# A change to a kernel

A Trainium2 kernel in raw Bass. Each change is traced through the code before it is run; then its result is given, and at the end why.

## The inputs

From the reference program:

~~~python
kernel_name = 'mk_gnn_preln_d1_gnn_r32_c66ab1'
~~~

The reference program's inputs, by name, type and shape:

~~~text
x: float32 [3125, 128]
src: int32 [53125]
dst: int32 [53125]
edge_attr_10: float32 [53125, 10]
edge_attr_4: float32 [53125, 4]
node_vec1: float32 [3125, 1]
L0_gnn_W_sc0: float32 [32, 32]
L0_gnn_W_sc1: float32 [32, 32]
L0_gnn_W_l10: float32 [32, 32]
L0_gnn_W_l11: float32 [32, 32]
L0_gnn_W_l20: float32 [64, 32]
L0_gnn_W_l21: float32 [64, 32]
L0_gnn_W_fc1: float32 [10, 100]
L0_gnn_W_fc2: float32 [100, 128]
~~~

## The kernel

This version passes the check below. Parts that the changes do not touch are left out, as marked.

~~~python
import math
from contextlib import ExitStack
import concourse.bass as bass
from concourse import mybir
P = 128
NODES, FEAT, MUL = 3125, 128, 32
EDGES, BASIS, HID = 53125, 10, 100
BASIS_ROWS = 32
GROUP = 4
CHUNKS = -(-NODES // P)
NP = CHUNKS * P
TQ = 4
QE = TQ * P
QUADS = -(-EDGES // QE)
BODY = 8
SLOTS = 8
EARLY = 4
TURNS = QUADS // BODY
TILES = QUADS * TQ
LEAD = 3
SLOTS_C = CHUNKS + LEAD
FLUSH_AT = (3, 5)
PAIRS = SLOTS_C // 2
FIRST_PAIR = LEAD // 2
WIN = 42
NK = 4
AHEAD = 7
AGG_CUTS = (0, 27, 53, 79, 91, 99)
LN_EPS = 1e-5
STD_AT = 4
HOT_CUTS = (0, 5, 9, 13, 17, 21, 25)
HOTS = len(HOT_CUTS) - 1
SEL_PARTS = (range(0, 2), range(2, 3), range(3, TQ))
LAST_ORDER = (TQ - 1,) + tuple(range(TQ - 1))
HOT_MAX = max(b - a for a, b in zip(HOT_CUTS, HOT_CUTS[1:]))
WARM = 12
WARM_END = 1
FILL = 4
ROUND_UP = 0.51
assert GROUP * BASIS_ROWS == P and BODY == 2 * GROUP and BASIS <= BASIS_ROWS
assert QUADS % BODY == 0 and SLOTS == BODY and EARLY < AHEAD < SLOTS
assert SLOTS_C == 2 * PAIRS and PAIRS > TURNS
assert HOT_CUTS[-1] == CHUNKS and HOTS < BODY - 1
C_SELF = math.sin(math.pi / 8) / math.sqrt(MUL)
C_AGG = (math.cos(math.pi / 8) / math.sqrt(2 * MUL) / math.sqrt(16.0)
         / math.sqrt(HID) / math.sqrt(MUL))
C_DOT = C_AGG / math.sqrt(3.0)
C_FC1 = 1.0 / math.sqrt(BASIS)
LOADS = [(0, 4), (4, 8), (12, 13)]
BATCHES = [(0, 4), (4, 4), (8, 4), (12, 4), (16, 9)]
LOAD_OF = [next(i for i, (c, m) in enumerate(LOADS) if c <= b < c + m) for b, _ in BATCHES]
GROUPS = [(c, min(4, CHUNKS - c)) for c in range(0, CHUNKS, 4)]
COLS = CHUNKS + EARLY * TQ
COL_BATCHES = BATCHES + [(CHUNKS + q * TQ, TQ) for q in range(EARLY)]
COL_GROUPS = GROUPS + [(CHUNKS + q * TQ, TQ) for q in range(EARLY)]
assert (len(GROUPS) - 2) % 3 == 2
BATCH_OF = [next(i for i, (b, m) in enumerate(COL_BATCHES) if b <= c < b + m) for c, _ in COL_GROUPS]
W_IN, W_SELF, W_AGG, W_DOT = 0, 128, 256, 384
W_COLS = W_DOT + 3 * 64
C_IDENT, C_NODE_W = 0, 128
C_FIRST = C_NODE_W + W_SELF
C_IOTA = C_NODE_W + W_COLS
C_DUE = C_IOTA + WIN
C_ATTR = C_DUE + QUADS
C_FC2 = C_ATTR + SLOTS_C
C_NODE = C_FC2 + P
C_COLS = C_NODE + CHUNKS
def edge_conv_program(nc, x, consts, fc1_w, src_idx, src_rows, dst_tiles, dst_quads,
                      edge_at, lengths, y_table, out):
    f32, i32 = mybir.dt.float32, mybir.dt.int32
    ALU = mybir.AluOpType
    ACT = mybir.ActivationFunctionType
    AX = mybir.AxisListType
    ctx = ExitStack()
    with ctx:
        def sb(name, shape, dt=f32):
            return ctx.enter_context(nc.sbuf_tensor(name, shape, dt))
        def pb(name):
            return ctx.enter_context(nc.psum_tensor(name, [P, 512], f32))
        def sem(name):
            return ctx.enter_context(nc.semaphore(name))
        out_sb = sb("out_sb", [P, SLOTS_C, FEAT])
        x_sb = out_sb[:, LEAD:, :]
        c_sb = sb("c_sb", [P, C_COLS])
        w_sb = c_sb[:, C_NODE_W:C_NODE_W + W_COLS]
        attr_all = c_sb[:, C_ATTR:C_ATTR + SLOTS_C]
# ... lines 87 to 99 left out
        h_all = sb("h_all", [P, SLOTS_C, P])
        h_t = h_all[:, LEAD:, :]
        self_scale = sb("self_scale", [P, SLOTS_C])
        h_stage = sb("h_stage", [P, 2, P])
# ... lines 104 to 106 left out
        ones = sb("ones", [P, P])
        fc1_sb = sb("fc1_sb", [P, P])
        len_sb = sb("len_sb", [P, 2, QE])
        idx_sb = sb("idx_sb", [P, TILES + AHEAD * TQ], i32)
# ... lines 111 to 113 left out
        ea_sb = sb("ea_sb", [P, TILES + TQ, NK])
        dq_sb = sb("dq_sb", [QUADS, QE], i32)
        q_min = sb("q_min", [QUADS, 1])
        q_max = sb("q_max", [QUADS, 1])
        q_span = sb("q_span", [QUADS, 1])
        diag = sb("diag", [QUADS, 2, QUADS])
        base_row = sb("base_row", [1, 1 + QUADS], i32)
        span_top = sb("span_top", [P, 1])
        rounds_sb = sb("rounds_sb", [P, 1], i32)
        slack = sb("slack", [P, QUADS])
        slack_min = sb("slack_min", [P, 1])
        one_round = sb("one_round", [P, 1])
        complete = sb("complete", [P, 1])
        again = sb("again", [P, 1], i32)
        h_sb = sb("h_sb", [P, 2, QE])
        y_src = sb("y_src", [P, SLOTS, TQ, FEAT + 1])
        prod = sb("prod", [P, 2, TQ, 2, FEAT])
        sel = sb("sel", [P, 2, TQ, NK, WIN])
        agg = sb("agg", [P, NK, SLOTS_C * P])
        blank = sb("blank", [P, 1, 1])
        stage_sb = sb("stage_sb", [P, NK, 2, P])
        edge_ps = [pb(f"edge_ps{i}") for i in range(GROUP)]
        agg_ps = [pb(f"agg_ps{i}") for i in range(2)]
        win_ps = pb("win_ps")
        flush_ps = pb("flush_ps")
        last_ps = [flush_ps, edge_ps[2]]
        rows_ps = win_ps[:, 0:FEAT]
        iota_ps = [a[:, NK * WIN:(NK + 1) * WIN] for a in agg_ps]
        xt_ps, y_ps = edge_ps[0:2], edge_ps[2:4] + agg_ps
        s_x = [sem(f"s_x{i}") for i in range(len(LOADS))]
        s_first = sem("s_first")
        s_const = sem("s_const")
        s_fc = sem("s_fc")
        s_idx = sem("s_idx")
        s_dst = sem("s_dst")
        s_dq = sem("s_dq")
        s_ea_first = sem("s_ea_first")
        s_ea = sem("s_ea")
        s_len = [sem(f"s_len{h}") for h in range(2)]
        s_src = sem("s_src")
        s_ones = sem("s_ones")
        s_zero = sem("s_zero")
        s_chain = sem("s_chain")
        s_diag = sem("s_diag")
        s_win = sem("s_win")
        s_rounds = sem("s_rounds")
        s_mean = sem("s_mean")
        s_var = sem("s_var")
        s_std = sem("s_std")
        s_warm = sem("s_warm")
        s_xn = sem("s_xn")
        s_xt = sem("s_xt")
        s_ht = sem("s_ht")
        s_y = sem("s_y")
        s_ysb = sem("s_ysb")
        s_early = sem("s_early")
        s_table = sem("s_table")
        s_once = sem("s_once")
        skipped = sem("skipped")
        s_wscaled = sem("s_wscaled")
        s_iota = sem("s_iota")
        idx_staged = sem("idx_staged")
        y_free = sem("y_free")
        quads_begun = sem("quads_begun")
        gathered = [sem(f"gathered{j}") for j in range(SLOTS - 1)]
        tile_gathered = [sem(f"tile_gathered{t}") for t in range(TQ - 1)]
        tile_done = sem("tile_done")
        fc1_done = sem("fc1_done")
        silu_done = sem("silu_done")
        fc2_done = sem("fc2_done")
        sel_done = sem("sel_done")
        prod_a_done = sem("prod_a_done")
        prod_b_done = sem("prod_b_done")
        agg_done = sem("agg_done")
        src_begun = sem("src_begun")
# ... lines 189 to 197 left out
        staged = sem("staged")
        waits_met = sem("waits_met")
        cleared = sem("cleared")
        mapped = sem("mapped")
        flushed = sem("flushed")
        s_out = sem("s_out")
        landed = sem("landed")
        ident = c_sb[:, C_IDENT:C_IDENT + P]
# ... lines 206 to 208 left out
        def columns(chunks, c, n):
            if c < CHUNKS:
                return chunks[:, c:c + n, :]
            return y_early[:, c - CHUNKS:c - CHUNKS + n, 0:FEAT]
        y_rows = y_table.rearrange("(c p) f -> p c f", p=P)
        out_rows = out.rearrange("(c p) f -> p c f", p=P)
        def last_pairs(pair):
            return nc.s_assert_within(
                pair, FIRST_PAIR, PAIRS - 1,
                skip_runtime_bounds_check_because="the loop over them ends at PAIRS")
        def clear_agg(engine, part):
            cuts = [c * P // 4 for c in AGG_CUTS] + [SLOTS_C * P]
            where = agg[:, :, cuts[part]:cuts[part + 1]]
            if engine is not nc.scalar:
                engine.memset(where, 0.0).then_inc(s_zero, 1)
            else:
                engine.memzero(where).then_inc(s_zero, 1)
        block = ctx.enter_context(nc.Block())
        @block.sync
        def _(sp):
            def load_x(i):
                c, n = LOADS[i]
                sp.dma_start(x_sb[:, c:c + n, :], x_rows[:, c:c + n, :]).then_inc(s_x[i], 16)
            def load_lengths(half, turn):
                cols = bass.ds((turn * 2 + half) * QE, QE)
                sp.dma_start(len_sb[:, half, :], lengths[:, cols]).then_inc(s_len[half], 16)
            sp.sem_inc(s_out, 16)
            sp.dma_start(idx_sb[:, :], src_idx).then_inc(s_idx, 16)
            load_x(0)
            sp.dma_start(c_sb[:, 0:C_FIRST], consts[:, 0:C_FIRST]).then_inc(s_first, 16)
            load_x(1)
            load_x(2)
            sp.dma_start(c_sb[:, C_FIRST:], consts[:, C_FIRST:]).then_inc(s_const, 16)
            sp.dma_start(dq_sb[:, :], dst_quads).then_inc(s_dq, 16)
            sp.dma_start(dst_sb[:, :], dst_tiles).then_inc(s_dst, 16)
            sp.dma_start(src_sb[:, :], src_rows[:, 0:P]).then_inc(s_src, 16)
            sp.dma_start(fc1_sb[:, :], fc1_w).then_inc(s_fc, 16)
            for half in range(2):
                load_lengths(half, 0)
            sp.dma_start(ea_sb[:, TILES:, :], edge_at[:, TILES:, :]).then_inc(s_ea_first, 16)
            for g, (c, n) in enumerate(GROUPS):
                sp.wait_ge(s_ysb, g + 1)
                sp.dma_start(y_rows[:, c:c + n, :], y_sb[:, c:c + n, :]).then_inc(s_table, 16)
            sp.wait_ge(s_table, 16 * len(GROUPS))
            sp.dma_start(ea_sb[:, 0:TILES, :], edge_at[:, 0:TILES, :]).then_inc(s_ea, 16)
            sp.wait_ge(s_again, 1)
            rounds = nc.sync.value_load(rounds_sb[0:1, 0:1], min_val=1, max_val=NP)
            first = nc.sync.value_load(again[0:1, 0:1], min_val=FIRST_PAIR, max_val=TURNS)
            with nc.sync.Fori(0, rounds) as r:
                with nc.sync.Fori(0, TURNS) as b:
                    turn = r * TURNS + b
                    for half in range(2):
                        sp.wait_ge(fc1_done, turn * BODY + GROUP * (half + 1))
                        load_lengths(half, b + 1)
                    sp.wait_ge(hot_apart, turn * HOTS + HOTS)
                    sp.sem_inc(src_begun, 1)
                    sp.dma_start(src_sb[:, :], src_rows[:, bass.ds((b + 1) * P, P)]).then_inc(s_src, 16)
                    sp.wait_ge(flushed, turn * 2 + 4)
                    sp.wait_ge(s_out, turn * 16 + 16)
                    sp.dma_start(out_rows[:, bass.ds(b * 2, 2), :],
                                 out_sb[:, bass.ds(b * 2, 2), :]).then_inc(s_out, 16)
            stores = rounds * TURNS + 1
            sp.wait_ge(s_out, stores * 16)
            sp.sem_inc(landed, 1)
            with nc.sync.Fori(0, PAIRS - first) as k:
                c = last_pairs(first + k) * 2
                for half in range(2):
                    sp.wait_ge(flushed, (rounds * TURNS + k) * 2 + 3 + half)
                    sp.dma_start(out_rows[:, bass.ds(c + half, 1), :],
                                 out_sb[:, bass.ds(c + half, 1), :]).then_inc(s_out, 16)
                sp.wait_ge(s_out, stores * 16 + k * 32 + 32)
                sp.sem_inc(landed, 1)
        @block.gpsimd
        def _(pool):
            nc.gpsimd.memset(blank[:, :, :], 0.0).then_inc(s_blank, 1)
            clear_agg(nc.gpsimd, 0)
            pool.wait_ge(s_idx, 16)
            for q in range(EARLY):
                for t in range(TQ):
                    pool.indirect_dma_start(
                        y_src[:, q, t, :], None, x[:, :],
                        bass.IndirectOffsetOnAxis(idx_sb[:, q * TQ + t:q * TQ + t + 1], 0),
                    ).then_inc(gathered[q], 16)
            def gather(j, step):
                pool.wait_ge(idx_staged, step + 1)
                pool.wait_ge(y_free, step + 1)
                pool.sem_inc(quads_begun, 1)
                slot = (j + EARLY) % SLOTS
                for t in range(TQ if slot < SLOTS - 1 else TQ - 1):
                    pool.indirect_dma_start(
                        y_src[:, slot, t, 0:FEAT], None, y_table[:, :],
                        bass.IndirectOffsetOnAxis(idx_now[:, slot, t:t + 1], 0),
                    ).then_inc(gathered[slot] if slot < SLOTS - 1 else tile_gathered[t], 16)
            pool.wait_ge(s_rounds, 1)
            rounds = nc.gpsimd.value_load(rounds_sb[0:1, 0:1], min_val=1, max_val=NP)
            pool.wait_ge(s_table, 16 * len(GROUPS))
            with nc.gpsimd.Fori(1, rounds * TURNS) as b:
                for j in range(BODY):
                    gather(j, b * BODY + j)
            for j in range(BODY - EARLY):
                gather(j, rounds * QUADS + j)
        @block.scalar
        def _(act):
            nc.scalar.preload_act_table(ACT.Sqrt)
            clear_agg(nc.scalar, 2)
            def stage(q_col, slot):
                nc.scalar.copy(idx_now[:, slot, :], idx_sb[:, q_col]).then_inc(idx_staged, 1)
            act.wait_ge(s_idx, 16)
# ... lines 317 to 319 left out
            def centre(g):
                c, n = COL_GROUPS[g]
                act.wait_ge(s_mean, BATCH_OF[g] + 1)
                for k in range(c, c + n):
                    nc.scalar.activation(columns(xn, k, 1), columns(x_sb, k, 1), ACT.Identity,
                                         bias=m_neg[:, k:k + 1], scale=2.0).then_inc(s_xn, 1)
            def relu(g):
                c, n = COL_GROUPS[g]
                act.wait_ge(s_xt, g + 1)
                nc.scalar.activation(columns(h_t, c, n),
                                     xt_ps[g % 2][:, 0:n * P].rearrange("p (n f) -> p n f", f=P),
                                     ACT.Relu).then_inc(s_ht, 1)
            def deviations(c, n, count):
                act.wait_ge(s_var, count)
                nc.scalar.activation(std[:, c:c + n], var[:, c:c + n], ACT.Sqrt).then_inc(s_std, 1)
            def one_hot(g, n):
                act.wait_ge(hot_read, n + 1)
                act.sem_inc(hot_begun, 1)
                lo, hi = HOT_CUTS[g], HOT_CUTS[g + 1]
                for c in range(lo, hi):
                    last = nc.scalar.activation(hot[:, g % 2, (c - lo) * P:(c - lo + 1) * P], src_sb[:, :],
                                                ACT.Abs, bias=node_neg[:, c:c + 1], scale=1.0)
                last.then_inc(hot_apart, 1)
                act.wait_ge(hot_apart, n + 1)
                both = hot[:, g % 2, 0:(hi - lo) * P]
                nc.scalar.activation(both, both, ACT.Relu, bias=1.0, scale=-1.0).then_inc(hot_made, 1)
# ... lines 346 to 365 left out
            def silu(j):
                nc.scalar.activation(h_sb[:, j % 2, :], edge_ps[j % GROUP][:, :], ACT.Silu,
                                     scale=C_FC1).then_inc(silu_done, 1)
            act.wait_ge(fc1_done, GROUP)
            silu(0)
            silu(1)
            def mapped_rows(turn):
                act.wait_ge(hot_read, turn * HOTS + HOTS + 2)
                nc.scalar.copy(y_src[:, SLOTS - 1, TQ - 1, 0:FEAT], rows_ps).then_inc(rows_mapped, 1)
            act.wait_ge(s_rounds, 1)
            rounds = nc.scalar.value_load(rounds_sb[0:1, 0:1], min_val=1, max_val=NP)
            with nc.scalar.Fori(0, rounds) as r:
                with nc.scalar.Fori(0, TURNS) as b:
                    for j in range(BODY):
                        step = r * QUADS + b * BODY + j
                        act.wait_ge(y_free, step + BODY + AHEAD + 1 - EARLY)
                        stage(bass.ds((b * BODY + j + AHEAD) * TQ, TQ), (j + AHEAD) % SLOTS)
                        if j % 2 == 0:
                            act.wait_ge(fc1_done, step + 4)
                        act.wait_ge(fc2_done, step + 2)
                        silu(j + 2)
                        turn = r * TURNS + b
# ... lines 388 to 391 left out
                        if j == BODY - 1:
                            act.wait_ge(s_src, turn * 16 + 32)
                            act.sem_inc(hot_begun, 1)
                            one_hot(0, turn * HOTS + HOTS)
        @block.vector
        def _(dve):
            links = [0]
            def link(ins):
                links[0] += 1
                ins.then_inc(s_chain, 1)
                dve.wait_ge(s_chain, links[0])
            def statistics(i):
                c, n = COL_BATCHES[i]
                if c < CHUNKS:
                    dve.wait_ge(s_x[LOAD_OF[i]], 16)
                else:
                    dve.wait_ge(gathered[(c - CHUNKS) // TQ], 16 * TQ)
                for k in range(c, c + n):
                    last = nc.vector.bn_stats(stats[:, k, :], columns(x_sb, k, 1).rearrange("p o f -> p (o f)"))
                link(last)
                nc.vector.scalar_tensor_tensor(m_neg[:, c:c + n], stats[:, c:c + n, 1], -1.0,
                                               stats[:, c:c + n, 4], ALU.mult,
                                               ALU.subtract).then_inc(s_mean, 1)
            def variances(c, n):
                cs = slice(c, c + n)
                m0, v0, m1, v1 = (stats[:, cs, k] for k in (1, 2, 4, 5))
                nc.vector.tensor_tensor(v_sum[:, cs], v0, v1, ALU.add)
                link(nc.vector.tensor_tensor(m_diff[:, cs], m0, m1, ALU.subtract))
                nc.vector.tensor_scalar(v_sum[:, cs], v_sum[:, cs], 1.0 / FEAT, LN_EPS, ALU.mult, ALU.add)
                link(nc.vector.scalar_tensor_tensor(m_sq[:, cs], m_diff[:, cs], 0.25, m_diff[:, cs],
                                                    ALU.mult, ALU.mult))
                nc.vector.tensor_tensor(var[:, cs], m_sq[:, cs], v_sum[:, cs], ALU.add).then_inc(s_var, 1)
            def scales(c, n, attr_of, count):
                cs = slice(c, c + n)
                dve.wait_ge(s_std, count)
                link(nc.vector.reciprocal(rstd[:, cs], std[:, cs]))
                link(nc.vector.scalar_tensor_tensor(y_scale[:, cs], rstd[:, cs], 0.5, attr_of,
                                                    ALU.mult, ALU.mult))
            def table(g):
                c, n = COL_GROUPS[g]
                dve.wait_ge(s_y, g + 1)
                nc.vector.tensor_tensor(
                    columns(y_sb, c, n), y_ps[g % 4][:, 0:n * P].rearrange("p (c f) -> p c f", f=FEAT),
                    y_scale[:, c:c + n].unsqueeze(2).to_broadcast([P, n, FEAT]), ALU.mult).then_inc(s_ysb, 1)
            nc.vector.memset(ones[:, :], 1.0).then_inc(s_ones, 1)
            clear_agg(nc.vector, 1)
# ... lines 438 to 440 left out
            for i in range(nb):
                statistics(i)
                if i == 0:
                    nc.vector.memset(out_sb[:, 0:LEAD, :], 0.0).then_inc(s_blank, 1)
                    nc.vector.memset(h_all[:, 0:LEAD, :], 0.0).then_inc(s_blank, 1)
                    nc.vector.memset(self_scale[:, 0:LEAD], 0.0).then_inc(s_blank, 1)
                    clear_agg(nc.vector, 3)
# ... lines 448 to 451 left out
            nc.vector.tensor_scalar(w_sb[:, W_SELF:W_AGG], w_sb[:, W_SELF:W_AGG], C_SELF, None,
                                    ALU.mult).then_inc(s_wscaled, 1)
            dve.wait_ge(s_dq, 16)
            nc.vector.tensor_reduce(q_min[:, :], dq_sb[:, :], AX.X, ALU.min)
# ... lines 456 to 474 left out
            nc.vector.tensor_scalar(rounds_sb[:, :], span_top[:, :], 1.0 / WIN, ROUND_UP,
                                    ALU.mult, ALU.add).then_inc(s_rounds, 1)
            nc.vector.tensor_scalar(one_round[:, :], span_top[:, :], float(WIN), float(TURNS - FIRST_PAIR),
                                    ALU.is_lt, ALU.mult)
# ... lines 479 to 481 left out
            nc.vector.tensor_scalar(again[:, :], complete[:, :], float(FIRST_PAIR), None,
                                    ALU.add).then_inc(s_again, 1)
            statistics(nb + 2)
            dve.wait_ge(s_dst, 16)
# ... lines 486 to 500 left out
            def build_sel(col, i, places, part=range(TQ)):
                for t in part:
                    last = nc.vector.scalar_tensor_tensor(
                        sel[:, i, t, :, :],
                        places.unsqueeze(1).to_broadcast([P, NK, WIN]),
                        dst_rel[:, bass.ds(col + t, 1)],
                        ea_sb[:, bass.ds(col + t, 1), :].rearrange("p o k -> p (o k)").unsqueeze(2)
                        .to_broadcast([P, NK, WIN]),
                        ALU.is_equal, ALU.mult)
                if part[-1] == TQ - 1:
                    last.then_inc(sel_done, 1)
            dve.wait_ge(s_ea_first, 16)
            build_sel(TILES, 0, iota)
            nc.vector.tensor_copy(self_scale[:, LEAD:], y_scale[:, 0:CHUNKS]).then_inc(s_blank, 1)
            scales(CHUNKS, EARLY * TQ, y_early[:, :, FEAT], 2)
            dve.wait_ge(s_rounds, 1)
            dve.wait_ge(s_again, 1)
            rounds = nc.vector.value_load(rounds_sb[0:1, 0:1], min_val=1, max_val=NP)
            def early_rows(g):
                c, n = COL_GROUPS[g]
                dve.wait_ge(s_y, g + 1)
                nc.vector.tensor_tensor(
                    columns(y_sb, c, n), y_ps[g % 4][:, 0:n * P].rearrange("p (c f) -> p c f", f=FEAT),
                    y_scale[:, c:c + n].unsqueeze(2).to_broadcast([P, n, FEAT]), ALU.mult).then_inc(s_early, 1)
            for g in range(ng, len(COL_GROUPS)):
                early_rows(g)
            dve.wait_ge(s_early, EARLY)
            nc.vector.memset(agg_ps[1][:, 0:NK * WIN], 0.0).then_inc(agg_done, 1)
            for places in iota_ps:
                last = nc.vector.tensor_copy(places, iota)
            last.then_inc(s_iota, 1)
            dve.wait_ge(s_zero, 6)
            dve.wait_ge(s_ea, 16)
            dve.wait_ge(s_iota, 1)
            def add_sums(base, i, step):
                dve.wait_ge(agg_done, step + 1)
                dve.wait_ge(summed, step + 1)
                here = agg[:, :, bass.ds(base, WIN)]
                nc.vector.tensor_tensor(
                    here, here, agg_ps[i][:, 0:NK * WIN].rearrange("p (k n) -> p k n", k=NK),
                    ALU.add).then_inc(summed, 1)
            def load_base(quad):
                return nc.vector.value_load(base_row[0:1, bass.ds(quad, 1)],
                                            min_val=0, max_val=SLOTS_C * P - WIN)
            def stage(c, half, n, adds):
                dve.wait_ge(mapped, n)
                dve.wait_ge(summed, adds)
                dve.sem_inc(waits_met, 1)
                nc.vector.tensor_copy(h_stage[:, half, :], h_all[:, bass.ds(c, 1), :].rearrange("p o f -> p (o f)"))
                nc.vector.tensor_copy(stage_sb[:, :, half, :],
                                      agg[:, :, bass.ds(c * P, P)]).then_inc(staged, 1)
            def clear(c, n):
                dve.wait_ge(staged, n)
                dve.sem_inc(waits_met, 1)
                nc.vector.tensor_copy(agg[:, :, bass.ds(c * P, P)],
                                      blank[:, :, :].to_broadcast([P, NK, P])).then_inc(cleared, 1)
            def to_output(c, ps, n, turn):
                dve.wait_ge(mapped, n + 2)
                dve.wait_ge(flushed, n + 1)
                dve.wait_ge(s_out, turn * 16 + 16)
                rows = out_sb[:, bass.ds(c, 1), :].rearrange("p o f -> p (o f)")
                nc.vector.scalar_tensor_tensor(
                    rows, ps[:, P:2 * P], self_scale[:, bass.ds(c, 1)], rows,
                    ALU.mult, ALU.add).then_inc(skipped, 1)
                dve.wait_ge(skipped, n)
                nc.vector.scalar_tensor_tensor(
                    rows, ps[:, 0:P], attr_all[:, bass.ds(c, 1)], rows,
                    ALU.mult, ALU.add).then_inc(flushed, 1)
            dve.sem_inc(mapped, 2)
            dve.sem_inc(flushed, 2)
            dve.wait_ge(s_blank, 5)
            with nc.vector.Fori(0, rounds) as r:
                dve.wait_ge(sel_done, r * QUADS + 1)
                nc.vector.tensor_scalar(dst_rel[:, :], dst_rel[:, :], float(WIN), None,
                                        ALU.subtract).then_inc(moved, 1)
                nc.vector.tensor_copy(base_row[:, 0:1], base_row[:, QUADS:]).then_inc(moved, 1)
                dve.wait_ge(moved, r * 3 + 2)
                nc.vector.tensor_scalar(base_row[:, 1:], base_row[:, 1:], float(WIN), float(SLOTS_C * P - WIN),
                                        ALU.add, ALU.min).then_inc(moved, 1)
                dve.wait_ge(moved, r * 3 + 3)
                dve.sem_inc(waits_met, 1)
                with nc.vector.Fori(0, TURNS) as b:
                    turn = r * TURNS + b
                    for j in range(BODY):
                        i = j % 2
                        quad = b * BODY + j
                        step = r * QUADS + quad
                        if j == 0:
                            base = load_base(quad)
                            last_base = load_base(QUADS)
                            first = nc.vector.value_load(again[0:1, 0:1], min_val=FIRST_PAIR, max_val=TURNS)
                        if j < BODY - 1:
                            dve.wait_ge(fc2_done, step + 2)
                            dve.wait_ge(gathered[j], turn * (16 * TQ) + 16 * TQ)
                            w = edge_ps[j % GROUP][:, :].rearrange("p (t k u) -> p t k u", t=TQ, k=4)
                            y = y_src[:, j, :, 0:FEAT].rearrange("p t (k u) -> p t k u", k=4)
                            pr = prod[:, i, :, :, :].rearrange("p t a (k u) -> p t a k u", k=4)
                            nc.vector.tensor_tensor(
                                pr[:, :, :, 0, :], w[:, :, 0:2, :],
                                y[:, :, 0:1, :].to_broadcast([P, TQ, 2, MUL]), ALU.mult)
                            nc.vector.tensor_tensor(
                                pr[:, :, 0, 1:4, :], w[:, :, 2:3, :].to_broadcast([P, TQ, 3, MUL]),
                                y[:, :, 1:4, :], ALU.mult).then_inc(prod_a_done, 1)
                            nc.vector.tensor_tensor(
                                pr[:, :, 1, 1:4, :], w[:, :, 3:4, :].to_broadcast([P, TQ, 3, MUL]),
                                y[:, :, 1:4, :], ALU.mult).then_inc(prod_b_done, 1)
                            next_base = load_base(quad + 1)
                            for k, at in enumerate(FLUSH_AT):
                                if j == at + 1:
                                    dve.wait_ge(cleared, turn * 2 + k + 1)
                            add_sums(base, 1 - i, step)
                            base = next_base
                            dve.wait_ge(prod_b_done, step + 1)
                            dve.sem_inc(y_free, 1)
                        else:
                            dve.wait_ge(fc2_done, step + 2)
                            for n, t in enumerate(LAST_ORDER):
                                if n == 0:
                                    dve.wait_ge(rows_mapped, turn + 2)
                                else:
                                    dve.wait_ge(tile_gathered[t], turn * 16 + 16)
                                w = edge_ps[j % GROUP][:, t * P:(t + 1) * P].rearrange("p (k u) -> p k u", k=4)
                                y = y_src[:, j, t, 0:FEAT].rearrange("p (k u) -> p k u", k=4)
                                pr = prod[:, i, t, :, :].rearrange("p a (k u) -> p a k u", k=4)
                                nc.vector.tensor_tensor(
                                    pr[:, :, 0, :], w[:, 0:2, :], y[:, 0:1, :].to_broadcast([P, 2, MUL]), ALU.mult)
                                first_half = nc.vector.tensor_tensor(
                                    pr[:, 0, 1:4, :], w[:, 2:3, :].to_broadcast([P, 3, MUL]), y[:, 1:4, :], ALU.mult)
                                second_half = nc.vector.tensor_tensor(
                                    pr[:, 1, 1:4, :], w[:, 3:4, :].to_broadcast([P, 3, MUL]), y[:, 1:4, :], ALU.mult)
                                if n < TQ - 1:
                                    second_half.then_inc(tile_done, 1)
                                if n == 0:
                                    add_sums(base, 1 - i, step)
                                if n < TQ - 1:
                                    build_sel((quad + 1) * TQ, 0, iota_ps[1 - i], SEL_PARTS[n])
                            first_half.then_inc(prod_a_done, 1)
                            second_half.then_inc(prod_b_done, 1)
                            dve.wait_ge(prod_b_done, step + 1)
                            dve.sem_inc(y_free, 1)
                        if j < BODY - 1:
                            build_sel((quad + 1) * TQ, (j + 1) % 2, iota_ps[1 - i])
                        for k, at in enumerate(FLUSH_AT):
                            n = turn * 2 + k + 1
                            if j == at:
                                stage(b * 2 + k, k, n, step + 2)
                                clear(b * 2 + k, n)
                            if j == at + 2:
                                to_output(b * 2 + k, flush_ps, n, turn)
                nc.vector.memset(self_scale[:, 0:2 * TURNS], 0.0).then_inc(s_once, 1)
                dve.wait_ge(s_once, r + 1)
            add_sums(last_base, (QUADS - 1) % 2, rounds * QUADS)
            with nc.vector.Fori(0, PAIRS - first) as k:
                n = (rounds * TURNS + k) * 2 + 1
                c = last_pairs(first + k) * 2
                for half in range(2):
                    stage(c + half, half, n + half, rounds * QUADS + 2)
                for half in range(2):
                    to_output(c + half, last_ps[half], n + half, rounds * TURNS)
        @block.tensor
        def _(pe):
            pe.sem_inc(fc2_done, 1)
            pe.sem_inc(hot_read, 2)
            pe.sem_inc(rows_mapped, 1)
            pe.wait_ge(s_ones, 1)
            for _ in range(WARM):
                last = nc.tensor.matmul(win_ps[:, 0:P], ones[:, :], ones[:, :], start=True, stop=True)
            last.then_inc(s_warm, 1)
            pe.wait_ge(s_first, 16)
            ng = len(COL_GROUPS)
            def transposes(g):
                c, n = COL_GROUPS[g]
                if g >= 2:
                    pe.wait_ge(s_ht, g - 1)
                for k in range(n):
                    pe.wait_ge(s_xn, c + k + 1)
                    last = nc.tensor.transpose(xt_ps[g % 2][:, k * P:(k + 1) * P],
                                               columns(xn, c + k, 1).rearrange("p o f -> p (o f)"), ident)
                last.then_inc(s_xt, 1)
            def maps(g):
                c, n = COL_GROUPS[g]
                pe.wait_ge(s_ht, g + 1)
                if g >= 4:
                    pe.wait_ge(s_ysb, g - 3)
                for k in range(n):
                    last = nc.tensor.matmul(y_ps[g % 4][:, k * P:(k + 1) * P],
                                            columns(h_t, c + k, 1).rearrange("p o f -> p (o f)"),
                                            w_sb[:, W_IN:W_IN + P], start=True, stop=True)
                last.then_inc(s_y, 1)
            for g in range(len(GROUPS)):
# ... lines 691 to 694 left out
            def windows():
                pe.wait_ge(s_diag, 1)
                pe.wait_ge(s_warm, 1)
                nc.tensor.matmul(win_ps[:, 0:2 * QUADS], ones[0:QUADS, :],
                                 diag[:, :, :].rearrange("q a n -> q (a n)"),
                                 start=True, stop=True).then_inc(s_win, 1)
            def fill():
                for _ in range(FILL):
                    nc.tensor.matmul(flush_ps[:, 0:P], ones[:, :], ones[:, :], start=True, stop=True)
            fill()
            transposes(len(GROUPS))
# ... lines 706 to 713 left out
            def fc1(half, pair):
                for q in (2 * pair, 2 * pair + 1):
                    rows = slice(q * BASIS_ROWS, (q + 1) * BASIS_ROWS)
                    nc.tensor.matmul(edge_ps[q][:, :], fc1_sb[rows, :], len_sb[rows, half, :],
                                     start=True, stop=True).then_inc(fc1_done, 1)
            def fc2(j):
                for t in range(TQ):
                    last = nc.tensor.matmul(edge_ps[j % GROUP][:, t * P:(t + 1) * P],
                                            h_sb[:, j % 2, t * P:(t + 1) * P], fc2_sb[:, :], start=True, stop=True)
                last.then_inc(fc2_done, 1)
            pe.wait_ge(s_rounds, 1)
            pe.wait_ge(s_again, 1)
            rounds = nc.tensor.value_load(rounds_sb[0:1, 0:1], min_val=1, max_val=NP)
            first = nc.tensor.value_load(again[0:1, 0:1], min_val=FIRST_PAIR, max_val=TURNS)
            pe.wait_ge(s_fc, 16)
            pe.wait_ge(s_len[0], 16)
            pe.wait_ge(s_ht, ng)
            pe.wait_ge(s_early, EARLY - 1)
            fc1(0, 0)
            fc1(0, 1)
            pe.wait_ge(s_wscaled, 2)
            pe.wait_ge(s_blank, 4)
            pe.wait_ge(s_early, EARLY)
            pe.wait_ge(silu_done, 1)
            fc2(0)
            def linear(half, n, ps, read):
                pe.wait_ge(staged, n)
                pe.wait_ge(flushed, read)
                nc.tensor.matmul(ps[:, P:2 * P], h_stage[:, half, :],
                                 w_sb[:, W_SELF:W_SELF + P], start=True, stop=True)
                o = ps[:, 0:P]
                nc.tensor.matmul(o, stage_sb[:, 0, half, :], w_sb[:, W_AGG:W_AGG + P], start=True, stop=False)
                for d in range(3):
                    cols = o.rearrange("p (k u) -> p k u", k=4)[:, 0:d + 2:d + 1, :]
                    wd = w_sb[:, W_DOT + 64 * d:W_DOT + 64 * (d + 1)].rearrange("p (k u) -> p k u", k=2)
                    last = nc.tensor.matmul(cols, stage_sb[:, 1 + d, half, :], wd, start=False, stop=(d == 2))
                last.then_inc(mapped, 1)
            def map_rows(g, turn):
                pe.wait_ge(hot_made, turn * HOTS + g + 1)
                if g == 0:
                    pe.wait_ge(rows_mapped, turn + 1)
                lo, hi = HOT_CUTS[g], HOT_CUTS[g + 1]
                for c in range(lo, hi):
                    last = nc.tensor.matmul(rows_ps, hot[:, g % 2, (c - lo) * P:(c - lo + 1) * P], y_sb[:, c, :],
                                            start=(c == 0), stop=(c == CHUNKS - 1))
                last.then_inc(hot_read, 1)
            with nc.tensor.Fori(0, rounds) as r:
                with nc.tensor.Fori(0, TURNS) as b:
                    for j in range(BODY):
                        i = j % 2
                        step = r * QUADS + b * BODY + j
                        if j < HOTS:
                            map_rows(j, r * TURNS + b)
                        pe.wait_ge(silu_done, step + 2)
                        fc2(j + 1)
                        pe.wait_ge(sel_done, step + 1)
                        if j < BODY - 1:
                            pe.wait_ge(prod_a_done, step + 1)
                            for t in range(TQ):
                                nc.tensor.matmul(agg_ps[i][:, 0:WIN], prod[:, i, t, 0, :], sel[:, i, t, 0, :],
                                                 start=(t == 0), stop=(t == TQ - 1))
                            pe.wait_ge(prod_b_done, step + 1)
                            for t in range(TQ):
                                last = nc.tensor.matmul(agg_ps[i][:, WIN:NK * WIN], prod[:, i, t, 1, :],
                                                        sel[:, i, t, 1:NK, :].rearrange("p k n -> p (k n)"),
                                                        start=(t == 0), stop=(t == TQ - 1))
                        else:
                            turn = r * TURNS + b
                            for n, t in enumerate(LAST_ORDER):
                                if n < TQ - 1:
                                    pe.wait_ge(tile_done, turn * (TQ - 1) + n + 1)
                                else:
                                    pe.wait_ge(prod_b_done, step + 1)
                                nc.tensor.matmul(agg_ps[i][:, 0:WIN], prod[:, i, t, 0, :], sel[:, i, t, 0, :],
                                                 start=(n == 0), stop=(n == TQ - 1), skip_group_check=True)
                                last = nc.tensor.matmul(agg_ps[i][:, WIN:NK * WIN], prod[:, i, t, 1, :],
                                                        sel[:, i, t, 1:NK, :].rearrange("p k n -> p (k n)"),
                                                        start=False, stop=(n == TQ - 1), skip_group_check=True)
                        last.then_inc(agg_done, 1)
                        if j % 2 == 1:
                            half = 1 - j // GROUP
                            if j % GROUP == 1:
                                pe.wait_ge(s_len[half], (r * TURNS + b) * 16 + 32 - 16 * half)
                            fc1(half, j // 2 % 2)
                        for k, at in enumerate(FLUSH_AT):
                            if j == at + 1:
                                n = (r * TURNS + b) * 2 + k + 1
                                linear(k, n, flush_ps, n + 1)
            for _ in range(WARM_END):
                last = nc.tensor.matmul(edge_ps[3][:, :], ones[:, :], y_sb[:, 0:4, :].rearrange("p c f -> p (c f)"),
                                        start=True, stop=True)
            last.then_inc(s_warm, 1)
            with nc.tensor.Fori(0, PAIRS - first) as k:
                for half in range(2):
                    n = (rounds * TURNS + k) * 2 + half + 1
                    linear(half, n, last_ps[half], n + 1 - half)
def kernel(x, src, dst, edge_attr_10, edge_attr_4, node_vec1, L0_gnn_W_sc0, L0_gnn_W_sc1,
           L0_gnn_W_l10, L0_gnn_W_l11, L0_gnn_W_l20, L0_gnn_W_l21, L0_gnn_W_fc1, L0_gnn_W_fc2):
    import numpy as np
    import concourse.bacc as bacc
    from concourse.bass_utils import run_bass_kernel_spmd
    f = np.float32
    def by_direction(a):
        v = a[:, MUL:].reshape(-1, MUL, 3).transpose(0, 2, 1).reshape(-1, 3 * MUL)
        return np.concatenate([a[:, :MUL], v], axis=1)
    def padded(a, rows):
        o = np.zeros((rows,) + a.shape[1:], a.dtype)
        o[:a.shape[0]] = a
        return o
    def blocks(w0, w1):
        o = np.zeros((FEAT, FEAT), f)
        for k, w in enumerate((w0, w1, w1, w1)):
            o[k * MUL:(k + 1) * MUL, k * MUL:(k + 1) * MUL] = w
        return o
    x, src, dst = np.asarray(x), np.asarray(src), np.asarray(dst)
    ea, lens = np.asarray(edge_attr_4), np.asarray(edge_attr_10)
    w20, w21 = np.asarray(L0_gnn_W_l20), np.asarray(L0_gnn_W_l21)
    E = QUADS * QE
    consts = np.zeros((P, C_COLS), f)
    node_w = consts[:, C_NODE_W:C_NODE_W + W_COLS]
    node_w[:, W_IN:W_IN + P] = blocks(L0_gnn_W_l10, L0_gnn_W_l11)
    node_w[:, W_SELF:W_SELF + P] = blocks(L0_gnn_W_sc0, L0_gnn_W_sc1)
    node_w[:, W_AGG:W_AGG + P] = blocks(w20[:MUL], w21[MUL:])
    for d in range(3):
# ... lines 838 to 845 left out
    for turn in range(TURNS):
        for k, at in enumerate(FLUSH_AT):
            consts[:, C_DUE + turn * BODY + at:C_DUE + QUADS] = max(0, (turn * 2 + k + 1 - LEAD) * P)
    fc1_w = np.zeros((GROUP, BASIS_ROWS, P), f)
    fc1_w[:, :BASIS, :HID] = L0_gnn_W_fc1
    def tiles(a, extra):
        t = a.reshape((TILES, P) + a.shape[1:])
        t = t.transpose((1, 0) + tuple(range(2, t.ndim)))
        return np.concatenate([t, t[:, :extra]], axis=1)
# ... lines 855 to 874 left out
    args = [nc.dram_tensor(k, a.shape, mybir.dt.from_np(a.dtype), kind="ExternalInput").ap()
            for k, a in arrays.items()]
    y_table = nc.dram_tensor("y_table", (NP, FEAT), mybir.dt.float32, kind="Internal").ap()
    out = nc.dram_tensor("out_dram", (SLOTS_C * P, FEAT), mybir.dt.float32, kind="ExternalOutput").ap()
# ... lines 879 to 883 left out
~~~

## The check

Each version is built for the chip and then run in the instruction-level simulator with its race detector on. The run must end, and the outputs must be finite and agree with the reference within bounds. A version can fail by a data race, a semaphore race, a deadlock, NaN or inf, wrong values, a read of memory that it has not written, or a refusal by the build. The simulator fills memory that was never written with NaN and refuses most reads of bytes that still belong to an earlier tile. The race detector takes semaphore waits and drains, with what follows from them, as order. Queue order serves between TensorE's matmuls and transposes, except in the row-tile case below; on another engine it does not order a compute instruction's write after an earlier compute instruction's read, whatever the distance. It also counts as data races, when nothing orders them, two engines on one PSUM bank and 32-partition quadrant, reads included; two matmuls from different row tiles of one tiling mode into one bank and quadrant; and two Pool instructions in which different Q7 cores both read or both write the same 16 partitions, the cores being counted from each operand's start partition. A wait on an engine's compute instruction covers its earlier compute instructions. Most reads of SBUF or PSUM bytes last written under another tensor's name are refused, padding included.

## Change 1, to the kernel above

~~~diff
--- before.py
+++ after.py
@@ -19,7 +19,7 @@
 TILES = QUADS * TQ
 LEAD = 3
 SLOTS_C = CHUNKS + LEAD
-FLUSH_AT = (3, 5)
+FLUSH_AT = (1, 4)
 PAIRS = SLOTS_C // 2
 FIRST_PAIR = LEAD // 2
 WIN = 42
@@ -170,6 +170,8 @@
         s_table = sem("s_table")
         s_once = sem("s_once")
         skipped = sem("skipped")
+        self_staged = sem("self_staged")
+        self_mapped = sem("self_mapped")
         s_wscaled = sem("s_wscaled")
         s_iota = sem("s_iota")
         idx_staged = sem("idx_staged")
@@ -242,13 +244,13 @@
             sp.dma_start(dq_sb[:, :], dst_quads).then_inc(s_dq, 16)
             sp.dma_start(dst_sb[:, :], dst_tiles).then_inc(s_dst, 16)
             sp.dma_start(src_sb[:, :], src_rows[:, 0:P]).then_inc(s_src, 16)
-            sp.dma_start(fc1_sb[:, :], fc1_w).then_inc(s_fc, 16)
-            for half in range(2):
-                load_lengths(half, 0)
             sp.dma_start(ea_sb[:, TILES:, :], edge_at[:, TILES:, :]).then_inc(s_ea_first, 16)
             for g, (c, n) in enumerate(GROUPS):
                 sp.wait_ge(s_ysb, g + 1)
                 sp.dma_start(y_rows[:, c:c + n, :], y_sb[:, c:c + n, :]).then_inc(s_table, 16)
+            sp.dma_start(fc1_sb[:, :], fc1_w).then_inc(s_fc, 16)
+            for half in range(2):
+                load_lengths(half, 0)
             sp.wait_ge(s_table, 16 * len(GROUPS))
             sp.dma_start(ea_sb[:, 0:TILES, :], edge_at[:, 0:TILES, :]).then_inc(s_ea, 16)
             sp.wait_ge(s_again, 1)
@@ -542,11 +544,14 @@
             def load_base(quad):
                 return nc.vector.value_load(base_row[0:1, bass.ds(quad, 1)],
                                             min_val=0, max_val=SLOTS_C * P - WIN)
-            def stage(c, half, n, adds):
+            def stage_self(c, half, n):
                 dve.wait_ge(mapped, n)
+                dve.sem_inc(waits_met, 1)
+                nc.vector.tensor_copy(h_stage[:, half, :],
+                                      h_all[:, bass.ds(c, 1), :].rearrange("p o f -> p (o f)")).then_inc(self_staged, 1)
+            def stage_sums(c, half, n, adds):
                 dve.wait_ge(summed, adds)
                 dve.sem_inc(waits_met, 1)
-                nc.vector.tensor_copy(h_stage[:, half, :], h_all[:, bass.ds(c, 1), :].rearrange("p o f -> p (o f)"))
                 nc.vector.tensor_copy(stage_sb[:, :, half, :],
                                       agg[:, :, bass.ds(c * P, P)]).then_inc(staged, 1)
             def clear(c, n):
@@ -554,18 +559,22 @@
                 dve.sem_inc(waits_met, 1)
                 nc.vector.tensor_copy(agg[:, :, bass.ds(c * P, P)],
                                       blank[:, :, :].to_broadcast([P, NK, P])).then_inc(cleared, 1)
-            def to_output(c, ps, n, turn):
+            def rows_of(c):
+                return out_sb[:, bass.ds(c, 1), :].rearrange("p o f -> p (o f)")
+            def skip(c, ps, n, turn):
+                dve.wait_ge(self_mapped, n)
+                dve.wait_ge(s_out, turn * 16 + 16)
+                nc.vector.scalar_tensor_tensor(
+                    rows_of(c), ps, self_scale[:, bass.ds(c, 1)], rows_of(c),
+                    ALU.mult, ALU.add).then_inc(skipped, 1)
+            def to_output(c, ps, n):
                 dve.wait_ge(mapped, n + 2)
                 dve.wait_ge(flushed, n + 1)
-                dve.wait_ge(s_out, turn * 16 + 16)
-                rows = out_sb[:, bass.ds(c, 1), :].rearrange("p o f -> p (o f)")
-                nc.vector.scalar_tensor_tensor(
-                    rows, ps[:, P:2 * P], self_scale[:, bass.ds(c, 1)], rows,
-                    ALU.mult, ALU.add).then_inc(skipped, 1)
                 dve.wait_ge(skipped, n)
                 nc.vector.scalar_tensor_tensor(
-                    rows, ps[:, 0:P], attr_all[:, bass.ds(c, 1)], rows,
+                    rows_of(c), ps[:, 0:P], attr_all[:, bass.ds(c, 1)], rows_of(c),
                     ALU.mult, ALU.add).then_inc(flushed, 1)
+            dve.sem_inc(s_once, 1)
             dve.sem_inc(mapped, 2)
             dve.sem_inc(flushed, 2)
             dve.wait_ge(s_blank, 5)
@@ -578,6 +587,8 @@
                 nc.vector.tensor_scalar(base_row[:, 1:], base_row[:, 1:], float(WIN), float(SLOTS_C * P - WIN),
                                         ALU.add, ALU.min).then_inc(moved, 1)
                 dve.wait_ge(moved, r * 3 + 3)
+                dve.wait_ge(s_once, r + 1)
+                dve.sem_inc(waits_met, 1)
                 dve.sem_inc(waits_met, 1)
                 with nc.vector.Fori(0, TURNS) as b:
                     turn = r * TURNS + b
@@ -643,20 +654,28 @@
                         for k, at in enumerate(FLUSH_AT):
                             n = turn * 2 + k + 1
                             if j == at:
-                                stage(b * 2 + k, k, n, step + 2)
+                                stage_self(b * 2 + k, k, n)
+                                stage_sums(b * 2 + k, k, n, step + 2)
                                 clear(b * 2 + k, n)
                             if j == at + 2:
-                                to_output(b * 2 + k, flush_ps, n, turn)
+                                dve.wait_ge(mapped, n + 2)
+                                skip(b * 2 + k, flush_ps[:, P:2 * P], n, turn)
+                                to_output(b * 2 + k, flush_ps, n)
                 nc.vector.memset(self_scale[:, 0:2 * TURNS], 0.0).then_inc(s_once, 1)
-                dve.wait_ge(s_once, r + 1)
             add_sums(last_base, (QUADS - 1) % 2, rounds * QUADS)
+            dve.wait_ge(s_once, rounds + 1)
+            dve.sem_inc(waits_met, 1)
             with nc.vector.Fori(0, PAIRS - first) as k:
                 n = (rounds * TURNS + k) * 2 + 1
                 c = last_pairs(first + k) * 2
                 for half in range(2):
-                    stage(c + half, half, n + half, rounds * QUADS + 2)
+                    stage_self(c + half, half, n + half)
                 for half in range(2):
-                    to_output(c + half, last_ps[half], n + half, rounds * TURNS)
+                    stage_sums(c + half, half, n + half, rounds * QUADS + 2)
+                for half in range(2):
+                    skip(c + half, edge_ps[half][:, 0:P], n + half, rounds * TURNS)
+                for half in range(2):
+                    to_output(c + half, last_ps[half], n + half)
         @block.tensor
         def _(pe):
             pe.sem_inc(fc2_done, 1)
@@ -736,11 +755,13 @@
             pe.wait_ge(s_early, EARLY)
             pe.wait_ge(silu_done, 1)
             fc2(0)
-            def linear(half, n, ps, read):
+            def self_map(half, n, ps, read):
+                pe.wait_ge(self_staged, n)
+                pe.wait_ge(flushed, read)
+                nc.tensor.matmul(ps, h_stage[:, half, :], w_sb[:, W_SELF:W_SELF + P],
+                                 start=True, stop=True).then_inc(self_mapped, 1)
+            def linear(half, n, ps):
                 pe.wait_ge(staged, n)
-                pe.wait_ge(flushed, read)
-                nc.tensor.matmul(ps[:, P:2 * P], h_stage[:, half, :],
-                                 w_sb[:, W_SELF:W_SELF + P], start=True, stop=True)
                 o = ps[:, 0:P]
                 nc.tensor.matmul(o, stage_sb[:, 0, half, :], w_sb[:, W_AGG:W_AGG + P], start=True, stop=False)
                 for d in range(3):
@@ -798,7 +819,8 @@
                         for k, at in enumerate(FLUSH_AT):
                             if j == at + 1:
                                 n = (r * TURNS + b) * 2 + k + 1
-                                linear(k, n, flush_ps, n + 1)
+                                self_map(k, n, flush_ps[:, P:2 * P], n + 1)
+                                linear(k, n, flush_ps)
             for _ in range(WARM_END):
                 last = nc.tensor.matmul(edge_ps[3][:, :], ones[:, :], y_sb[:, 0:4, :].rearrange("p c f -> p (c f)"),
                                         start=True, stop=True)
@@ -806,7 +828,9 @@
             with nc.tensor.Fori(0, PAIRS - first) as k:
                 for half in range(2):
                     n = (rounds * TURNS + k) * 2 + half + 1
-                    linear(half, n, last_ps[half], n + 1 - half)
+                    self_map(half, n, edge_ps[half][:, 0:P], n + 1 - half)
+                for half in range(2):
+                    linear(half, (rounds * TURNS + k) * 2 + half + 1, last_ps[half])
 def kernel(x, src, dst, edge_attr_10, edge_attr_4, node_vec1, L0_gnn_W_sc0, L0_gnn_W_sc1,
            L0_gnn_W_l10, L0_gnn_W_l11, L0_gnn_W_l20, L0_gnn_W_l21, L0_gnn_W_fc1, L0_gnn_W_fc2):
     import numpy as np
~~~

### Trace

1. Hunks in order.
 - `FLUSH_AT` goes from (3, 5) to (1, 4). It drives `C_DUE`, the DVE stage and output steps, and PE's flush step.
 - New semaphores `self_staged` and `self_mapped`.
 - SP: the `fc1_sb` and `len_sb` loads move behind the `s_ysb` waits.
 - DVE: `stage` splits into `stage_self` (`h_stage`) and `stage_sums` (`stage_sb`). `to_output` splits into `skip` and `to_output`. `s_once` starts at 1.
 - DVE: the wait on `s_once` moves to the head of the round and behind the last `add_sums`.
 - DVE flush: waits `mapped` n + 2, then `skip`, then `to_output`.
 - DVE tail: four small loops; `skip` reads `edge_ps[half][:, 0:P]`.
 - PE: `linear` splits into `self_map` and `linear`. The tail's `self_map` writes banks `edge_ps[0]` and `edge_ps[1]`.

2. Constants: CHUNKS 25, SLOTS_C 28, PAIRS 14, QUADS 104, TURNS 13. With (1, 4), outputs fall at j = 3 and 6, PE's flushes at j = 2 and 5, and the `cleared` waits at j = 2 and 5. All are below 7, so no branch is skipped. The host's `C_DUE` uses the same tuple. If slack is missing, `again` is meant to send the tail over pairs 1..13, where rows accumulate. The lines forming `complete` are left out. For evenly spread edges, turn 12, j = 1, the base is near 2910 against a due row of 2816; at j = 4 it is about 3000 against 2944. Nothing printed gives wrong values here.

3. Can SP's new load order deadlock? SP waits `s_ysb` 1..7 before loading `fc1_sb`. Those counts come from `table`, which needs `s_y` from `maps`. PE waits `s_fc` only just before `fc1(0, 0)`, which overwrites banks 0 to 3, so the maps of the seven groups must precede it. `maps(10)` waits `s_ysb` 7 and needs no fc1 data. ACT's first fc1 wait, `fc1_done` GROUP, guards `silu(0)`; the lines before it are partly left out. No cycle shows. The readers still wait `s_fc` and `s_len`.

4. In-loop counts. n = 1: `stage_self` waits `mapped` 1 (it starts at 2) and raises `self_staged` to 1. PE waits 1 and `flushed` 2, and raises `self_mapped` to 1. `linear` raises `mapped` to 3, and DVE waits 3, then 1. n = 2: PE waits `flushed` 3, after the first output. n = 26 (last turn, rounds = 1): `flushed` 27 is 2 + 25. Before `skip` reads `flush_ps`, `mapped` n + 2 has ended PE's writes in that bank, so there is no collision. `h_stage` and `stage_sb` reuse is covered by `mapped` n, since n - 2's maps precede it on PE.

5. Is `s_once` sound? The first wait is for 1, met by the `sem_inc`; the next is for 2, met only by round 0's memset; the tail waits rounds + 1. The memset follows `dve.wait_ge(skipped, n)` of the last flush, so the earlier read of `self_scale` is finished. `self_scale` is next read after the moved wait. This closes.

6. Tail counts, T = rounds * 13, k = 0. `stage_self` raises `self_staged` to 2T + 1 and 2T + 2, under `mapped` 2T + 2. PE's two `self_map` calls both wait `flushed` 2T + 2, which holds. `skip` takes `skipped` to 2T + 2, then `to_output` waits 2T + 1 and 2T + 2. `mapped` waits of 2T + 3 and 2T + 4 come from the two linears. At k = 1 PE's write to `edge_ps[0]` waits `self_staged` 2T + 3, raised by a DVE instruction behind the earlier skips. There is no deadlock, and the DVE-PE pair is ordered.

7. Who else last used the tail's new banks? Bank `edge_ps[0]`: in the last turn `fc1` at j = 5 refills banks 0 and 1. ACT at j = 6 runs silu(8) on bank 0. PE at j = 7 waits `silu_done` step + 2, which counts silu(0), silu(1) and those of steps through step - 1, so silu(8) is included. Bank 0 closes with that wait.

8. Bank `edge_ps[1]`: ACT at j = 7 runs `silu(j + 2)` = silu(9), reading `edge_ps[9 % 4]` = `edge_ps[1]`. For rounds = 1, step 103, its completion makes `silu_done` 106. PE's last wait there is 105. In an inner turn the next j = 0 waits step + 2 = 106, but after the last turn no such wait follows. Does another wait cover silu(9) before `self_map(1, ..., edge_ps[1][:, 0:P])`?

9. The candidates, one at a time.
 - `self_staged` and `flushed` come from DVE. DVE passes `agg_done` for the last quad, which comes from PE.
 - DVE's own waits on work from ACT at j = 7 are `rows_mapped` turn + 2 and, through Pool, `tile_gathered`. The gather of quad 103 uses `idx_staged` 108, staged by ACT at step 96, before silu(9).
 - `hot_made` for g = 5 is taken at PE's j = 5, before PE's last matmuls; it serves one_hot(5).
 - SP's `hot_apart` wait is for turn * 6 + 6, one_hot(5) again. The next count comes from one_hot(0) behind silu(9), and SP does not wait for it.
 - ACT's `y_free` and `fc2_done` waits order ACT after others, not the reverse.

10. `rows_mapped` remains. Its copy is made by `mapped_rows`, whose call is left out (lines 388 to 391). The whole printed `if j == BODY - 1` block holds `s_src`, `hot_begun` and one_hot(0), with no `mapped_rows`. Its wait, `hot_read` turn * 6 + 8, is met by PE's j = 5, and `HOTS < BODY - 1` hints at a call at j = 6. A call at j = 6 precedes silu(9) and cannot cover it. Only a call at j = 7 after the silu would. The printed lines favour the uncovered case without settling it.

11. Consequence if uncovered: ACT reads the whole bank `edge_ps[1]` while PE's `self_map` may write its columns 0 to 127, and DVE's `skip` reads it too. The Trainium skill's PSUM page says any two of these engines on one bank and quadrant must be kept apart by a semaphore, reads included. silu(9) would normally finish long before, but elapsed time is not order. The earlier tail used `flush_ps` and `edge_ps[2]`, which no trailing silu reads, so this exposure is new.

12. Weighing: counts, the load order, `s_once` and the flush banks close. The one open place is the tail's use of `edge_ps[1]` against silu(9), with no covering wait printed. The forecast is a data race there, with some doubt from the unseen call of `mapped_rows`.

Verdict before the run: it fails with a data race (chance of passing: 24 in 100).

### Result

The version failed with a data race.

~~~text
PsumBankConflict: PSUM bank conflict (core 0): PE WRITE(edge_ps1) and the earlier Activation READ(edge_ps1) both use PSUM bank 1, partitions 0-31, and nothing orders them: the earlier instruction is Activation instruction #685 and engine PE is only synchronized with Activation instructions through #683.
Prior Instruction I-838 : ACT Activation wait:S[fc2_done]>=R[Activation_tmp_835] out=[dt.float32@h_sb_set+512:[[1024, 128], [1, 512]]] in=[dt.float32@edge_ps1_set:[[512, 128], [1, 512]], 0, 0.31622776601683794, 0] func=ActivationFunctionType.Silu  update:S[silu_done]++1
Current Instruction I-2482 :  PE Matmult wait:S[flushed]>=R[PE_tmp_2476] out=[dt.float32@edge_ps1_set:[[512, 128], [1, 128]]] in=[dt.float32@c_sb_set+256:[[1031, 128], [1, 128]], dt.float32@h_stage_set+128:[[256, 128], [1, 128]]] start_tensor_calc=True stop_tensor_calc=True tile_size=(128, 128) tile_position=(0, 0)  update:S[self_mapped]++1
~~~

## Trying a fix

Step 8 found it: Activation #685, a Silu reading `edge_ps1` into `h_sb`+512, is silu(9). PE's tail `self_map`, with `h_stage`+128, is half 1 and knows Activation only through #683. PE needs the full `silu_done` count, `rounds * QUADS + 2`, before the tail.

~~~diff
--- before.py
+++ after.py
@@ -822,4 +822,5 @@
                                 self_map(k, n, flush_ps[:, P:2 * P], n + 1)
                                 linear(k, n, flush_ps)
+            pe.wait_ge(silu_done, rounds * QUADS + 2)
             for _ in range(WARM_END):
                 last = nc.tensor.matmul(edge_ps[3][:, :], ones[:, :], y_sb[:, 0:4, :].rearrange("p c f -> p (c f)"),
~~~

`silu_done` gets two counts before the loop and one per step, so `rounds * QUADS + 2` is exactly its total and includes silu(9). Everything the last silu seems to need from PE or DVE precedes the new wait, so a deadlock is unlikely. DVE's `skip` follows through `self_mapped`. The remaining risk is a second fault in the tail that the first one hid, or one on a left-out line. Chance of passing: 88 in 100.

The patched version passed the check.

The run confirms the added wait closes the race and that the counts reach it without deadlock; the patched version was not run on a chip. The patch cures the fault. It gives up a little overlap: the `WARM_END` matmul and half 0's first `self_map` now wait too, though neither touches `edge_ps[1]`. The same wait placed between that loop and `Fori` would free the matmul.

## Why change 1 failed

The deciding rule is that two engines on one PSUM bank and quadrant must be ordered, reads included. It is in the message and in the Trainium skill's PSUM page. Before the change the tail used `flush_ps` and `edge_ps[2]`. The last Silu on the latter, silu(6), is covered by PE's later `silu_done` waits.

On a chip an actual overlap raises PSUM_COLLISION and corrupts reads. Whether it overlaps in time is not run; much PE and DVE work lies between.

The trace in hindsight. The forecast was right and by the real cause. Steps 8 and 9 decided it.

Step 2's two rough bases are slightly low, though not wrong as estimates. "the base is near 2910": quad 97 gives 97 * 512 / 53125 * 3125, about 2921. "about 3000": quad 100 gives about 3012. Both still exceed 2816 and 2944, so the conclusion holds.

Step 10 rested on left-out lines 388 to 391 and inferred a call of `mapped_rows` at j = 6. The result settles that no wait covers the Silu, so the call does not stand behind silu(9), but not at which j it stands. Step 3 says that `fc1(0, 0)` overwrites banks 0 to 3; it writes banks 0 and 1, and `fc1(0, 1)` writes banks 2 and 3. The conclusion there does not change, since both calls follow the `s_fc` wait. Step 2 also leaned on unseen lines for `complete`. Step 3's unseen ACT lines are supported by the patched version, which keeps the load order and passed.

To carry over. When a tail after a software-pipelined loop takes over a PSUM bank, find each other engine's last access to that bank, read or write, run-ahead accesses included. Check that a wait, direct or through another engine, orders it before the tail's first access, since a wait that the next iteration would have made is missing.
